# A change to a kernel

A Trainium2 kernel in raw Bass. Each change is traced through the code before it is run; then its result is given, and at the end why.

## The inputs

The reference program's inputs, by name, type and shape:

~~~text
x: float32 [3327, 256]
adj: int32 [3327, 3327]
L0_gnn_W: float32 [256, 256]
L0_gnn_r: float32 [512, 1]
L0_ffn_gate_w: float32 [256, 8]
L0_ffn_gate_b: float32 [8]
L0_ffn_W1: float32 [8, 256, 512]
L0_ffn_b1: float32 [8, 512]
L0_ffn_W2: float32 [8, 512, 256]
L0_ffn_b2: float32 [8, 256]
L1_gnn_weight: float32 [256, 256]
L1_gnn_weight_u: float32 [4, 64, 1]
L1_gnn_weight_v: float32 [4, 64, 1]
L1_gnn_bias: float32 [1, 256]
L1_gnn_proj_w: float32 [256, 256]
L1_gnn_proj_b: float32 [256]
L1_ffn_Wr: float32 [256, 8]
L1_ffn_br: float32 [8]
L1_ffn_ln_g: float32 [8, 256]
L1_ffn_ln_b: float32 [8, 256]
L1_ffn_W1: float32 [8, 256, 1024]
L1_ffn_b1: float32 [8, 1024]
L1_ffn_W2: float32 [8, 1024, 256]
L1_ffn_b2: float32 [8, 256]
~~~

## The kernel

This version passes the check below. Parts that the changes do not touch are left out, as marked.

~~~python
from contextlib import ExitStack
import concourse.bass as bass
from concourse import mybir
ALU = mybir.AluOpType
ACT = mybir.ActivationFunctionType
F32 = mybir.dt.float32
BF16 = mybir.dt.bfloat16
U8 = mybir.dt.uint8
I8 = mybir.dt.int8
U32 = mybir.dt.uint32
F8 = mybir.dt.float8e4
F8W = mybir.dt.float8e5
I32 = mybir.dt.int32
AXX = mybir.AxisListType.X
P = 128
NODES = 3327
T = 26
# ... lines 18 to 36 left out
IDLE_PRODUCTS = 32
IN_VALUES = 6
SIDES = (0, 12, T)
GROUPS = ((0, 12), (12, 21), (21, T))
# ... lines 41 to 44 left out
        self.H = heads
        self.HD = D // heads
        self.B = bins
        self.W = width
        self.NQ = 3 if heads > 1 else 2
        self.blocks = NP // width
        self.tail = NP - self.blocks * width
# ... lines 52 to 54 left out
def program(nc, x_in, adjT, w0T, w0, r0, w1, w1T, uv1, proj_wT, bias1, proj_b1,
# ... lines 56 to 58 left out
    with ctx:
        def sb(name, shape, dt=F32):
            return ctx.enter_context(nc.sbuf_tensor(name, shape, dt))
        def sem(name):
            held.append(nc.alloc_semaphore(name=name))
            return held[-1]
# ... lines 65 to 70 left out
        bank = [ctx.enter_context(nc.psum_tensor(f"bank{i}", [P, 512], F32)) for i in range(8)]
        X = sb("X", [P, T * D])
        arena = sb("arena", [P, ARENA])
        def words(start, n):
            return arena[:, start:start + n]
        mask = words(MASK_AT, MASK_WORDS).bitcast(U8)
        V = words(V_AT, T * VW)
        ident = sb("ident", [P, P])
        zeros = sb("zeros", [P, 512], BF16)
# ... lines 80 to 92 left out
        q_cols = sb("q_cols", [P, 3 * 4 * T])
# ... lines 94 to 123 left out
        def constants_gpsimd(pool):
            pool.memset(ident[:, :], 0.0).then_inc(id_zero, 1)
# ... lines 126 to 128 left out
            pool.memset(zeros[:, :], 0.0).then_inc(const_ready, 1)
# ... lines 130 to 172 left out
        class Attention:
            def __init__(self, L, tag):
# ... lines 175 to 201 left out
                self.ones_row = words(k, P)
# ... lines 203 to 207 left out
                self.qt = words(k, L.NQ * P)
# ... lines 209 to 213 left out
                RW = L.NQ * H * L.W
                self.rows = [words(k + r * RW, RW) for r in range(2)]
                k += 2 * RW
                self.slots = 2 if H > 1 else self.RING
                self.prob = [words(k + s * H * L.W, H * L.W) for s in range(self.slots)]
                k += self.slots * H * L.W
                if H > 1:
                    self.live = [words(k + s * H * L.W // 4, H * L.W // 4).bitcast(U8) for s in range(2)]
# ... lines 222 to 227 stand in the diff
                assert k <= ARENA, (tag, k)
                self.nt = L.W // P
# ... lines 230 to 259 left out
                self.bin_steps = sem(tag + "bin_steps")
                self.edge_ready = sem(tag + "edge_ready")
# ... lines 262 to 267 stand in the diff
                self.exps = sem(tag + "exps")
                self.qt_ready = sem(tag + "qt_ready")
                self.qt_copied = sem(tag + "qt_copied")
# ... lines 271 to 274 left out
                self.rows_loaded = [sem(f"{tag}rows_loaded{s}") for s in range(2)]
# ... lines 276 to 310 left out
            def values_sync(self, sp):
                wc = self.w_cols
                mats = [(w0T, w0, r0), (w1, w1T, uv1)][self.L.H > 1]
# ... lines 314 to 325 left out
            def values_vector(self, v):
                L, H = self.L, self.L.H
                v.memset(self.ones_row[:, :], 1.0).then_inc(self.reach_best, 1)
# ... lines 329 to 376 left out
            def values_scalar(self, a):
                layer_norm_sqrt(a, self)
                with a.Fori(0, PAIRS) as i:
                    for s in range(2):
                        a.wait_ge(self.tp_ready[s], i + 1 + 1)
                        a.wait_ge(self.vp_ready[s], i + 1)
                        a.copy(self.xt[s], bank[s][:, 0:D]).then_inc(self.xt_ready[s], 1)
# ... lines 384 to 464 left out
            def far_vector(self, v):
                H = self.L.H
                st = self.far_steps
                v.tensor_reduce(far[:, :], reach_all[:, 0:2 * H], AXX, ALU.max).then_inc(st, 1)
                v.tensor_tensor(edges[:, 0:H], reach_all[:, 0:H], reach_all[:, H:2 * H], ALU.add).then_inc(st, 1)
                v.wait_ge(st, 2)
                v.tensor_reduce(edges[:, H:H + 1], edges[:, 0:H], AXX, ALU.max).then_inc(st, 1)
                v.wait_ge(st, 3)
                v.scalar_tensor_tensor(out=far[:, :], in0=edges[:, H:H + 1], scalar=QUICK_REACH / QUICK_SPAN,
                                       in1=far[:, :], op0=ALU.mult, op1=ALU.max).then_inc(st, 1)
                v.wait_ge(st, 4)
                v.tensor_scalar(is_far[:, :], far[:, :], QUICK_REACH, None, ALU.is_ge)
            def own_row_tensor(self, pe):
                HT = self.L.H * T
                for s in range(2):
                    pe.wait_ge(self.vp_free[s], PAIRS + 1)
                pe.transpose(bank[0][0:HT, 0:P], s_all[:, HT:2 * HT], ident[:, :]).then_inc(self.own_turned, 1)
            def own_row_scalar(self, a):
                HT = self.L.H * T
                a.wait_ge(self.own_turned, 1)
                a.copy(self.own, bank[0][0:HT, 0:P]).then_inc(self.own_copied, 1)
            def own_row_sync(self, sp):
                HT = self.L.H * T
# ... lines 488 to 490 left out
            def reach_tensor(self, pe):
                H2 = 2 * self.L.H
                pe.wait_ge(self.reach_part, 2)
                pe.transpose(bank[7][0:H2, 0:P], reach[:, 0:H2], ident[:, :]).then_inc(self.reach_turned, 1)
# ... lines 495 to 537 left out
            def rows_vector(self, v):
                L, H, B = self.L, self.L.H, self.L.B
                HB, HT = H * B, H * T
# ... lines 541 to 560 left out
                v.tensor_tensor(m, si, m, ALU.add).then_inc(self.m_steps, 1)
                v.wait_ge(self.m_steps, 1)
                v.scalar_tensor_tensor(out=found[:, 0:HT], in0=m, scalar=SLOPE, in1=m, op0=ALU.mult, op1=ALU.max
                                       ).then_inc(self.m_steps, 1)
                v.wait_ge(self.m_steps, 2)
                v.tensor_tensor(q_cols[:, 0:HT], si, found[:, 0:HT], ALU.subtract).then_inc(self.m_steps, 1)
                v.scalar_tensor_tensor(out=q_cols[:, HT:2 * HT], in0=si, scalar=SLOPE, in1=found[:, 0:HT],
                                       op0=ALU.mult, op1=ALU.subtract).then_inc(self.m_steps, 1)
                for q in range(2):
                    v.wait_ge(self.qt_ready, q + 1)
                    last = v.tensor_copy(self.qt[0:HT, q * P:(q + 1) * P], bank[q][0:HT, 0:P]
                                         ).then_inc(self.qt_copied, 1)
            def rows_scalar(self, a):
                HT = self.L.H * T
                a.activation(d_all[:, 0:HT], s_all[:, 0:HT], ACT.Exp, scale=SLOPE)
                a.wait_ge(self.m_steps, 4)
                a.activation(q_cols[:, HT:2 * HT], q_cols[:, HT:2 * HT], ACT.Exp).then_inc(self.exps, 1)
            def rows_tensor(self, pe):
                HT = self.L.H * T
                pe.wait_ge(self.exps, 1)
                pe.wait_ge(self.cpos_done, 1)
                for q in range(2):
                    pe.transpose(bank[q][0:HT, 0:P], q_cols[:, q * HT:(q + 1) * HT], ident[:, :]
                                 ).then_inc(self.qt_ready, 1)
            def rows_sync(self, sp):
                HT = self.L.H * T
                sp.wait_ge(self.qt_copied, 2)
                sp.dma_start(qd[0:2 * HT, :].rearrange("(q r) p -> r q p", r=HT),
                             self.qt[0:HT, 0:2 * P].rearrange("r (q p) -> r q p", p=P)).then_inc(self.q_stored, 16)
                sp.wait_ge(self.q_stored, 16)
            def group_columns(self, g):
                t0, t1 = GROUPS[g]
                if g == 0:
                    return [bank[5 + (t - t0) // 8][:, at((t - t0) % 8 * 64, 64)] for t in range(t0, t1)]
                return [bank[3 + (t - t0) // 3][:, at(D + 1 + (t - t0) % 3 * 64, 64)] for t in range(t0, t1)]
            def group_count(self, pe, g, c):
                t0 = GROUPS[g][0]
                for n, col in enumerate(self.group_columns(g)):
                    a = c * NP + (t0 + n) * P
# ... lines 600 to 603 left out
            def first_count_tensor(self, pe):
                pe.wait_ge(self.edge_ready, 1)
                for b in (5, 6):
                    pe.matmul(bank[b][:, :], zeros[:, 0:P], zeros[:, :], start=True, stop=True)
# ... lines 608 to 611 left out
                    last = self.group_count(pe, 0, c)
                last.then_inc(self.counted, 1)
# ... lines 614 to 621 stand in the diff
                per = 8 if g == 0 else 3
                first = 5 if g == 0 else 3
# ... lines 624 to 629 left out
            def group_rows(self, v, g):
                t0, t1 = GROUPS[g]
                n, B = t1 - t0, self.L.B
                v.wait_ge(self.cpos_done, self.CPOS[g])
                f, m, si = found[:, t0:t1], m_row[:, t0:t1], s_all[:, T + t0:T + t1]
# ... lines 635 to 639 left out
                v.tensor_tensor(m, si, m, ALU.add).then_inc(self.m_steps, 1)
                v.wait_ge(self.m_steps, 4 * g + 1)
                v.scalar_tensor_tensor(out=f, in0=m, scalar=SLOPE, in1=m, op0=ALU.mult, op1=ALU.max
                                       ).then_inc(self.m_steps, 1)
                v.wait_ge(self.m_steps, 4 * g + 2)
                v.tensor_tensor(q_cols[:, t0:t1], si, f, ALU.subtract).then_inc(self.m_steps, 1)
                v.scalar_tensor_tensor(out=q_cols[:, T + t0:T + t1], in0=si, scalar=SLOPE, in1=f,
                                       op0=ALU.mult, op1=ALU.subtract).then_inc(self.m_steps, 1)
            def first_rows_vector(self, v):
                for k in range(IN_VALUES, PAIRS):
                    first_shift(v, k)
                v.wait_ge(self.counted, 1)
# ... lines 652 to 659 stand in the diff
                a.activation(q_cols[:, T + t0:T + t1], q_cols[:, T + t0:T + t1], ACT.Exp).then_inc(self.exps, 1)
            def first_rows_scalar(self, a):
# ... lines 662 to 667 stand in the diff
                    sp.wait_ge(self.qt_copied, 1)
                    sp.dma_start(qd[0:2 * T, :].rearrange("(q r) p -> r q p", r=T)[t0:t1],
                                 self.qt[0:t1 - t0, 0:2 * P].rearrange("r (q p) -> r q p", p=P)
# ... lines 671 to 673 left out
                sp.wait_ge(self.exps, g + 1)
                for q in range(2):
                    sp.dma_start(qd[q * T + t0:q * T + t1, :].rearrange("t p -> p t"),
                                 q_cols[:, q * T + t0:q * T + t1], allow_slow_non_contiguous=True
                                 ).then_inc(self.q_stored, 16)
                sp.wait_ge(self.q_stored, 16 + 32 * g)
            def single_sync(self, sp):
# ... lines 681 to 687 stand in the diff
                    if b == 7:
                        self.group_sync(sp, 2)
                    sp.wait_ge(self.rows_free[r], b // 2 + 1)
                    sp.dma_start(self.rows[r].rearrange("p (q w) -> p q w", w=L.W)[:, :, 0:w],
                                 q_all[:, b * L.W:b * L.W + w].partition_broadcast(P)).then_inc(self.rows_loaded[r], 16)
            def each_block(self, eng, body):
                with eng.Fori(0, self.L.blocks // 2) as bp:
                    for r in range(2):
                        body(2 * bp + r, bp, r, self.nt)
                body(self.L.blocks, self.L.blocks // 2, 0, self.L.tail // P)
            def attend_sync(self, sp):
                L = self.L
                q_all = qd[0:L.NQ * L.H * T, :].rearrange("(r t) p -> r (t p)", t=T)
                def body(b, bp, r, nt):
                    sp.wait_ge(self.rows_free[r], bp + 1)
                    w = nt * P
                    sp.dma_start(self.rows[r].rearrange("p (q w) -> p q w", w=L.W)[:, :, 0:w],
                                 q_all[:, at(b * L.W, w)].partition_broadcast(P)).then_inc(self.rows_loaded[r], 16)
                self.each_block(sp, body)
            def attend_scalar(self, a):
                L, H = self.L, self.L.H
                def body(b, bp, r, nt):
                    a.wait_ge(self.rows_loaded[r], 16 * (bp + 1))
                    with a.Fori(0, PAIRS) as i:
                        for s in range(2):
                            for h in range(H):
                                a.wait_ge(self.exp_used[h], b * T + 2 * i + s + 1)
                                a.activation(self.exp_bank[h][:, 0:nt * P], self.rows[r][:, h * L.W:h * L.W + nt * P],
# ... lines 716 to 718 left out
            def attend_vector(self, v):
                L, H, W = self.L, self.L.H, self.L.W
                def body(b, bp, r, nt):
                    w = nt * P
                    rows = self.rows[r]
                    with v.Fori(0, PAIRS) as i:
                        for s in range(2):
                            c = 2 * i + s
                            v.wait_ge(self.prob_used[s], b * PAIRS + i + 1)
                            for h in range(H):
                                v.wait_ge(self.exp_ready[h], b * T + c + 1)
                                v.scalar_tensor_tensor(
                                    out=self.prob[s][:, h * W:h * W + w], in0=rows[:, (H + h) * W:(H + h) * W + w],
                                    scalar=d_all[:, at(h * T + c, 1)], in1=self.exp_bank[h][:, 0:w],
                                    op0=ALU.mult, op1=ALU.max).then_inc(self.exp_used[h], 1)
                                v.scalar_tensor_tensor(
                                    out=self.live[s][:, h * W:h * W + w],
                                    in0=rows[:, (2 * H + h) * W:(2 * H + h) * W + w],
                                    scalar=neg_sj[:, at(h * T + c, 1)], in1=mask[:, at(c * NP + b * W, w)],
# ... lines 738 to 740 left out
                            pv = self.prob[s].rearrange("p (h w) -> p h w", w=W)[:, :, 0:w]
                            v.tensor_tensor(pv, pv, self.live[s].rearrange("p (h w) -> p h w", w=W)[:, :, 0:w],
# ... lines 743 to 767 left out
            def attend_tensor(self, pe):
                L, H, W = self.L, self.L.H, self.L.W
                cols = H * (L.HD + 1)
                def body(b, bp, r, nt):
                    pe.wait_ge(self.acc_free, b + 1)
                    for n in range(nt):
                        pe.matmul(bank[n][:, 0:cols], zeros[:, 0:P], zeros[:, 0:cols], start=True, stop=True)
                    with pe.Fori(0, PAIRS) as i:
                        for s in range(2):
                            c = 2 * i + s
                            pe.wait_ge(self.prob_ready[s], b * PAIRS + i + 1)
                            for n in range(nt):
                                for h in range(H):
                                    hw = L.HD + 1
                                    last = pe.matmul(bank[n][:, h * hw:(h + 1) * hw],
                                                     self.prob[s][:, h * W + n * P:h * W + (n + 1) * P],
# ... lines 784 to 787 left out
            RING = 8
            def each_chunk(self, eng, body):
                R = self.RING
                with eng.Fori(0, T // R) as i:
# ... lines 792 to 799 left out
                    o = self.attn_out[:, i * 2 * D:(i + 1) * 2 * D]
                    a.activation(o, o, ACT.Gelu).then_inc(self.out_ready, 1)
# ... lines 802 to 808 stand in the diff
                        a.activation(self.exp_bank[s][:, 0:nt * P], self.rows[r][:, 0:nt * P], ACT.Exp,
                                     bias=s_all[:, at(c, 1)]).then_inc(self.exp_ready[s], 1)
# ... lines 811 to 828 left out
                block_of(8, self.L.tail // P)
# ... lines 830 to 833 left out
            def single_vector(self, v, stat):
                L, W, nt_, R = self.L, self.L.W, self.nt, self.RING
                assert L.blocks == 8 and T == 3 * R + 2
                def larger(b, nt, c, q, i):
# ... lines 838 to 840 left out
                    v.scalar_tensor_tensor(out=self.prob[q][:, 0:w], in0=self.rows[r][:, W:W + w],
                                           scalar=d_all[:, at(c, 1)], in1=self.exp_bank[s][:, 0:w],
                                           op0=ALU.mult, op1=ALU.max).then_inc(self.exp_used[s], 1)
                def masked(b, nt, c, q, i):
                    w, s, used = nt * P, q % 2, b * PAIRS + R // 2 * i + q // 2
                    v.wait_ge(self.exp_used[s], used + 2)
                    v.tensor_tensor(self.prob[q][:, 0:w], self.prob[q][:, 0:w], mask[:, at(c * NP + b * W, w)],
# ... lines 848 to 872 left out
                def block_of(b, nt):
# ... lines 874 to 895 left out
                    with v.Fori(1, n) as i:
# ... lines 897 to 908 left out
                for b in range(L.blocks):
                    block_of(b, nt_)
                block_of(L.blocks, L.tail // P)
# ... lines 912 to 915 left out
                normalise(L.blocks, L.tail // P)
                add_pairs(12, PAIRS)
                stats_of(12, PAIRS)
            def single_tensor(self, pe):
                L = self.L
                def block_of(b, nt):
# ... lines 922 to 925 left out
                    for n in range(nt):
                        pe.matmul(bank[3 * r + n][:, 0:w], zeros[:, 0:P], zeros[:, 0:w], start=True, stop=True)
# ... lines 928 to 942 left out
                    pe.matmul(bank[3 * r][:, 0:64], zeros[:, 0:P], zeros[:, 0:64], start=False, stop=False,
                              skip_group_check=True).then_inc(self.acc_done[r], 1)
                for b in range(L.blocks):
# ... lines 946 to 952 stand in the diff
                    sp.wait_ge(self.x_added, i + 1)
                    sp.dma_start(xd[at(i * 2 * P, 2 * P), :].rearrange("(t p) d -> p t d", p=P),
# ... lines 955 to 957 left out
        class Signed:
            W = 512
            NT = W // P
            BLOCKS = NP // W
            STEP = 4
            STEPS = T // STEP
            HC = 65
            KW = 3 * HC
            def __init__(self, A, tag):
                self.A, self.H = A, A.L.H
                assert self.BLOCKS == 6 and NP - 6 * self.W == self.W // 2 and T == 4 * self.STEPS + 2
                k = WORK_AT
                pw = T * 2 * self.KW // 2
                self.parts = [words(k + s * pw, pw).bitcast(BF16) for s in range(2)]
                k += 2 * pw
# ... lines 973 to 979 stand in the diff
                    self.split.append([words(k, size), words(k + size, size)])
                    k += 2 * size
# ... lines 982 to 984 left out
                self.sums = words(k, self.NT * 2 * self.HC)
                k += self.NT * 2 * self.HC
# ... lines 987 to 990 left out
                self.row_steps = sem(tag + "row_steps")
                self.scale_steps = sem(tag + "scale_steps")
# ... lines 993 to 999 stand in the diff
                self.split_used = [sem(f"{tag}split_used{s}") for s in range(3)]
                self.bank_free = [sem(f"{tag}bank_free{r}") for r in range(2)]
                self.fold_steps = sem(tag + "fold_steps")
                self.waited = {e: sem(tag + "waited_" + e) for e in ("a", "dve", "pe")}
                start_at_one.extend(self.row_used + [self.pos_ready, self.parts_ready] + self.neg_ready + self.split_used + self.bank_free)
            def each_block(self, eng, body):
                with eng.Fori(0, self.BLOCKS // 2) as j:
                    for r in range(2):
                        body(j, r, self.NT)
                body(self.BLOCKS // 2, 0, self.NT // 2)
            def row_sync(self, sp):
                H = self.H
                flat = qd.rearrange("r p -> (r p)")
                with sp.Fori(0, H) as h:
                    def body(j, r, nt):
                        sp.wait_ge(self.row_used[r], h * (4 - r) + j + 1)
                        sp.dma_start(self.row[r][:, 0:nt * P],
                                     flat[at(((2 * H + h) * T) * P + (2 * j + r) * self.W, nt * P)]
                                     .partition_broadcast(P)).then_inc(self.row_loaded[r], 16)
                    self.each_block(sp, body)
            def sign_scalar(self, a):
                H, W = self.H, self.W
# ... lines 1022 to 1024 left out
                a.activation(q_cols[:, 0:2 * H * T], q_cols[:, 0:2 * H * T], ACT.Exp).then_inc(self.exp_ready, 1)
                a.activation(self.steep_sj, s_all[:, 0:H * T], ACT.Copy, scale=STEEP).then_inc(self.steep_ready, 1)
                a.wait_ge(self.steep_ready, 1)
                for h in range(H):
                    def body(j, r, nt, h=h):
# ... lines 1030 to 1040 stand in the diff
                                                    self.row[r][:, 0:nt * P], ACT.Sigmoid, scale=STEEP,
                                                    bias=self.steep_sj[:, h * T + c + q:h * T + c + q + 1],
                                                    saturate=False)
                            last.then_inc(self.sign_ready[slot], 1)
# ... lines 1045 to 1052 stand in the diff
                c0 = group * self.STEP
                f = self.scaled.rearrange("p (k c x) -> p k c x", k=2, c=self.STEP)[:, :, 0:chunks, :]
                out_ = self.parts[h % 2][:, at(c0 * 2 * self.KW, chunks * 2 * self.KW)].rearrange(
                    "p (c k g x) -> p k c g x", c=chunks, k=2, g=3)
                return c0, h * 7 + group, f, out_
            def part_scale(self, v, h, group, chunks):
# ... lines 1059 to 1062 left out
                for kind, e in enumerate((self.exp_sj, d_all)):
                    last = v.tensor_tensor(f[:, kind, :, :], vals,
# ... lines 1065 to 1067 left out
            def part_round(self, v, h, group, chunks, g):
                _, nth, f, out_ = self.part_views(h, group, chunks)
                v.wait_ge(self.scale_steps, nth * 4 + 2 * g + 1)
                v.tensor_copy(out_[:, :, :, g, :], f).then_inc(self.scale_steps, 1)
            def part_rest(self, v, h, group, chunks):
                _, nth, f, out_ = self.part_views(h, group, chunks)
                v.wait_ge(self.scale_steps, nth * 4 + 2)
                v.tensor_tensor(f, f, out_[:, :, :, 0, :], ALU.subtract).then_inc(self.scale_steps, 1)
            def part_low(self, v, h, group, chunks):
                _, nth, f, out_ = self.part_views(h, group, chunks)
# ... lines 1078 to 1086 left out
            def split_vector(self, v):
                H, W, NT, HC = self.H, self.W, self.NT, self.HC
                HT, st = H * T, self.row_steps
                si, top, low = s_all[:, HT:2 * HT], m_row[:, 0:HT], found[:, 0:HT]
                for h in range(H):
                    v.tensor_scalar(top[:, h * T:(h + 1) * T], si[:, h * T:(h + 1) * T], reach_all[:, h:h + 1], None,
                                    ALU.add).then_inc(st, 1)
                v.wait_ge(st, H)
                v.scalar_tensor_tensor(out=low, in0=top, scalar=SLOPE, in1=top, op0=ALU.mult, op1=ALU.max
                                       ).then_inc(st, 1)
                v.wait_ge(st, H + 1)
                v.tensor_tensor(q_cols[:, 0:HT], si, low, ALU.subtract).then_inc(st, 1)
                v.scalar_tensor_tensor(out=q_cols[:, HT:2 * HT], in0=si, scalar=SLOPE, in1=low, op0=ALU.mult,
                                       op1=ALU.subtract).then_inc(st, 1)
# ... lines 1101 to 1104 left out
                def step(b, k, c, chunks, nt, sslot, sn, slot, n_slot, nth):
                    w = nt * P // 4
                    def ring(t):
                        return t.bitcast(U32).rearrange("p (q w) -> p q w", w=W // 4)[:, 0:chunks, 0:w]
                    m = m32[:, at(c * NW, chunks * NW)].rearrange("p (q w) -> p q w", w=NW)[:, :, at(k * (W // 4), w)]
                    sg = ring(self.sign[sslot])
                    pos, neg = (ring(t) for t in self.split[slot])
                    v.wait_ge(self.sign_ready[sslot], sn + 1)
                    v.wait_ge(self.split_used[slot], n_slot + 1)
                    v.scalar_tensor_tensor(out=pos, in0=sg, scalar=1, in1=m, op0=ALU.logical_shift_left,
                                           op1=ALU.bitwise_and).then_inc(self.pos_ready, 1)
                    v.scalar_tensor_tensor(out=neg, in0=sg, scalar=0x08080808, in1=m, op0=ALU.bitwise_xor,
                                           op1=ALU.bitwise_and).then_inc(self.neg_ready[slot], 1)
# ... lines 1118 to 1120 left out
                def fold_sum(first, last, h, k, j, r, nt):
                    if first == 0:
                        v.wait_ge(self.split_used[2], h * 7 + k + 2)
                    for n in range(first, min(last, nt)):
                        done = v.tensor_reduce(self.sums[:, n * 2 * HC:(n + 1) * 2 * HC]
                                               .rearrange("p (k x) -> p k x", k=2),
                                               bank[r * NT + n][:, 0:6 * HC]
                                               .rearrange("p (k g x) -> p k x g", k=2, g=3), AXX, ALU.add)
                        if n == nt - 1:
                            done.then_inc(st_, 1)
                            v.wait_ge(st_, (h * 7 + k) * 7 + 1)
                            v.sem_inc(self.bank_free[r], 1)
                def fold_scale(h, k, j, r, nt):
                    ac = q_cols[:, 0:2 * H * T].rearrange("p (k q) -> p q k", k=2)[:, at(h * T + k * NT, nt), :]
# ... lines 1135 to 1153 left out
                def fold_out(h, k, j, r, nt):
                    base = (h * 7 + k) * 7
                    xh = X[:, at(k * NT * D, nt * D)].rearrange("p (n d) -> p n d", d=D)[:, :, at(h * 64, 64)]
# ... lines 1157 to 1160 left out
                def fold(*block):
                    fold_sum(0, 4, *block)
                    for f in (fold_scale, fold_kinds, fold_den, fold_inverse, fold_norm, fold_out):
                        f(*block)
                def first_block():
                    for c in range(2):
                        step(0, 0, 4 * c, 4, NT, c, 0, c, 0, c)
                        self.scale_group(v, 0, 1 + c, 4)
                    for c in range(2):
                        step(0, 0, 8 + 4 * c, 4, NT, c, 1, c, 1, 2 + c)
                        self.scale_group(v, 0, 3 + c, 4)
# ... lines 1172 to 1186 stand in the diff
                    fold_kinds(*earlier)
# ... lines 1188 to 1194 stand in the diff
                    fold_norm(*earlier)
                    step(b, k, 20, 4, nt, 1, b * 3 + 2, 1, b * 3 + 2, b * 7 + 5)
# ... lines 1197 to 1218 stand in the diff
                    for p in range(2):
# ... lines 1220 to 1226 stand in the diff
                                pe.wait_ge(self.pos_ready, b * 7 + st + 2)
                                pe.wait_ge(self.neg_ready[slot], nth + 2)
                                pe.sem_inc(self.waited["pe"], 1)
                                for q in range(4 if st < self.STEPS else 2):
                                    c = st * 4 + q
# ... lines 1232 to 1238 stand in the diff
                                last.then_inc(self.split_used[slot], 1)
                        self.each_block(pe, body)
        class Experts:
            def __init__(self, hidden, tag, weights_at, scratch_at, second_norm):
                self.HID, self.tag, self.second_norm = hidden, tag, second_norm
# ... lines 1244 to 1346 left out
                self.exps = sem(tag + "exps")
# ... lines 1348 to 1402 left out
            def route_vector(self, v):
# ... lines 1404 to 1406 left out
                def step(ins):
                    n[0] += 1
                    ins.then_inc(r, 1)
                    v.wait_ge(r, n[0])
# ... lines 1411 to 1433 left out
                def spread(a):
# ... lines 1435 to 1455 left out
                v.wait_ge(self.exps, 2)
# ... lines 1457 to 1525 left out
            def route_scalar(self, a):
                layer_norm_sqrt(a, self)
                if self.second_norm:
                    a.wait_ge(self.var_ready, 2)
                    a.activation(self.scale_x, self.scale_x, ACT.Sqrt).then_inc(self.sd_ready, 1)
                def turned(i):
                    for s in range(2):
                        a.wait_ge(self.tp_ready[s], i + 2)
                        a.copy(self.xt[s], bank[s][:, 0:D]).then_inc(self.xt_ready[s], 1)
# ... lines 1535 to 1540 left out
                with a.Fori(0, 3) as i:
                    turned(i)
                if self.second_norm:
                    a.wait_ge(self.x_spilled, 16)
                a.wait_ge(self.scales_ready, 1)
                with a.Fori(3, PAIRS) as i:
                    turned(i)
                    scaled(i - 3)
                with a.Fori(PAIRS - 3, PAIRS) as i:
                    scaled(i)
                a.wait_ge(self.picked, 3)
                a.activation(self.posx, self.posx, ACT.Exp).then_inc(self.exps, 1)
                a.activation(self.e2, self.e2, ACT.Exp).then_inc(self.exps, 1)
            def route_tensor(self, pe):
                pe.wait_ge(self.loaded, 32)
                def turn(i, s):
                    pe.wait_ge(self.xn_ready[s], i + 2)
                    pe.wait_ge(self.xt_ready[s], i + 1)
                    for k in range(KC):
                        last = pe.transpose(bank[s][:, k * P:(k + 1) * P], self.xn[s][:, k * P:(k + 1) * P],
                                            ident[:, :])
                    last.then_inc(self.tp_ready[s], 1)
                def logits_of(i, s):
                    pe.wait_ge(self.xt_ready[s], i + 2)
                    for k in range(KC):
                        last = pe.matmul(bank[2][:, at((2 * i + s) * E, E)], self.xt[s][:, k * P:(k + 1) * P],
                                         self.gate[:, k * E:(k + 1) * E], start=(k == 0), stop=(k == KC - 1))
                    last.then_inc(self.lg_done, 1)
# ... lines 1569 to 1575 stand in the diff
                    for s in range(2):
                        turn(i + s, 1 - s)
# ... lines 1578 to 1585 left out
                pe.matmul(bank[5][:, 0:2 * SLOT_TILES], zeros[:, 0:P], zeros[:, 0:2 * SLOT_TILES],
# ... lines 1587 to 1598 left out
            def tiles_sync(self, sp, w1m, b1m, b2m):
# ... lines 1600 to 1605 left out
                if not self.second_norm:
                    sp.dma_start(self.b1, b1m).then_inc(self.b_loaded, 16)
                sp.dma_start(self.b2, b2m.partition_broadcast(P)).then_inc(self.b_loaded, 16)
                with sp.Fori(0, RUN_TILES // 2 - 1) as i:
# ... lines 1610 to 1636 left out
            def tiles_tensor(self, pe):
                HID, HC = self.HID, self.HC
# ... lines 1639 to 1684 left out
            def tiles_scalar(self, a):
                HC = self.HC
                def keep_x(g, s):
                    if not self.second_norm:
                        a.copy(self.rxt[s], bank[4][:, 0:D]).then_inc(self.xgt_ready[s], 1)
# ... lines 1690 to 1737 left out
        def layer_norm_stats(v, sems, nth=1, done=False):
# ... lines 1739 to 1744 left out
            st = stats[:, :].rearrange("p (t k) -> p t k", k=6)
            half_sum, half_diff, m2 = mv[:, 0:T], mv[:, T:2 * T], mv[:, 2 * T:3 * T]
            v.tensor_tensor(half_sum, st[:, :, 1], st[:, :, 4], ALU.add).then_inc(sems.aggr, 1)
            v.tensor_tensor(half_diff, st[:, :, 1], st[:, :, 4], ALU.subtract).then_inc(sems.aggr, 1)
            v.tensor_tensor(m2, st[:, :, 2], st[:, :, 5], ALU.add).then_inc(sems.aggr, 1)
# ... lines 1750 to 1770 left out
        with nc.Block() as block:
            @block.sync
            def _(sp):
# ... lines 1774 to 1776 left out
            def _(a):
                A0.values_sync(a)
            @block.tensor
            def _(pe):
                give_ones(pe, a0_ones[1::2])
            @block.gpsimd
            def _(pool):
# ... lines 1784 to 1786 left out
        with nc.Block() as block:
            @block.sync
            def _(sp):
                give_ones(sp, x0_ones)
                for t in (xs, xd, out):
                    sp.dma_start(t[NP:NP + P, :], zeros[:, :].bitcast(F32)).then_inc(spare_clean, 16)
# ... lines 1793 to 1796 left out
            def _(pool):
# ... lines 1798 to 1803 left out
            def _(v):
# ... lines 1805 to 1811 left out
            def _(a):
# ... lines 1813 to 1816 left out
            def _(pe):
# ... lines 1818 to 1822 left out
        def experts_blocks(X_, totals, next_ones, gate_w, gate_b, w1m, b1m, w2m, b2m, ln=None):
            with nc.Block() as block:
                @block.sync
                def _(sp):
                    X_.route_sync(sp, gate_w, gate_b, b1m, w2m, totals[0], ln)
                @block.gpsimd
                def _(pool):
                    X_.route_gpsimd(pool)
                @block.vector
                def _(v):
                    X_.route_vector(v)
                @block.scalar
                def _(a):
                    X_.route_scalar(a)
                @block.tensor
                def _(pe):
                    X_.route_tensor(pe)
            with nc.Block() as block:
                @block.sync
                def _(sp):
# ... lines 1843 to 1845 left out
                def _(pool):
                    X_.tiles_gpsimd(pool, totals)
                @block.vector
                def _(v):
                    X_.tiles_vector(v)
                @block.scalar
                def _(a):
                    X_.tiles_scalar(a)
                @block.tensor
                def _(pe):
# ... lines 1856 to 1864 left out
        with nc.Block() as block:
            @block.sync
            def _(sp):
# ... lines 1868 to 1871 left out
            def _(v):
# ... lines 1873 to 1877 left out
            def _(a):
# ... lines 1879 to 1883 left out
            def _(pe):
# ... lines 1885 to 1891 left out
        with nc.Block() as block:
            @block.sync
            def _(sp):
# ... lines 1895 to 1901 left out
            def _(v):
# ... lines 1903 to 1910 left out
            def _(a):
# ... lines 1912 to 1918 left out
            def _(pe):
                with pe.If(pe.value_load(is_far[0:1, 0:1], min_val=0, max_val=1) > 0):
                    A1.count_tensor(pe)
                    A1.rows_tensor(pe)
                    pe.wait_ge(A1.qt_copied, 2)
# ... lines 1924 to 1928 left out
def kernel(x, adj, L0_gnn_W, L0_gnn_r, L0_ffn_gate_w, L0_ffn_gate_b, L0_ffn_W1, L0_ffn_b1, L0_ffn_W2, L0_ffn_b2,
# ... lines 1930 to 1942 left out
    r0 = np.asarray(L0_gnn_r).reshape(2, D)
# ... lines 1944 to 1982 left out
~~~

## The check

Each version is built for the chip and then run in the instruction-level simulator with its race detector on. The run must end, and the outputs must be finite and agree with the reference within bounds. A version can fail by a data race, a semaphore race, a deadlock, NaN or inf, wrong values, a read of memory that it has not written, or a refusal by the build. The simulator fills memory that was never written with NaN and refuses most reads of bytes that still belong to an earlier tile. The race detector takes semaphore waits and drains, with what follows from them, as order. Queue order serves between TensorE's matmuls and transposes, except in the row-tile case below; on another engine it does not order a compute instruction's write after an earlier compute instruction's read, whatever the distance. It also counts as data races, when nothing orders them, two engines on one PSUM bank and 32-partition quadrant, reads included; two matmuls from different row tiles of one tiling mode into one bank and quadrant; and two Pool instructions in which different Q7 cores both read or both write the same 16 partitions, the cores being counted from each operand's start partition. A wait on an engine's compute instruction covers its earlier compute instructions. Most reads of SBUF or PSUM bytes last written under another tensor's name are refused, padding included.

## Change 1, to the kernel above

~~~diff
--- before.py
+++ after.py
@@ -222,6 +222,7 @@
                     k += 2 * H * L.W // 4
                 else:
                     self.attn_out = words(k, T * D)
+                    self.spread = [words(k + q * L.W, L.W) for q in range(2)]
                     k += T * D
                     self.exp_spare = words(k, 1)
                     k += 1
@@ -262,6 +263,9 @@
                 self.above_ready = sem(tag + "above_ready")
                 self.cpos_done = sem(tag + "cpos_done")
                 self.counted = sem(tag + "counted")
+                self.spread_diag = sem(tag + "spread_diag")
+                self.spread_done = sem(tag + "spread_done")
+                self.row_kept = sem(tag + "row_kept")
                 self.found_done = sem(tag + "found_done")
                 self.top_done = sem(tag + "top_done")
                 self.m_steps = sem(tag + "m_steps")
@@ -614,8 +618,12 @@
                 pe.wait_ge(self.exps, 1)
                 t0, t1 = GROUPS[0]
                 for q in range(2):
-                    pe.transpose(bank[7][0:t1 - t0, q * P:(q + 1) * P], q_cols[:, q * T + t0:q * T + t1], ident[:, :]
+                    pe.transpose(bank[4][0:t1 - t0, q * P:(q + 1) * P], q_cols[:, q * T + t0:q * T + t1], ident[:, :]
                                  ).then_inc(self.qt_ready, 1)
+                for q in range(2):
+                    pe.wait_ge(self.spread_diag, q + 1)
+                    pe.matmul(bank[6 + q][:, 0:self.nt * P], self.ones_row, self.spread[q], start=True, stop=True
+                              ).then_inc(self.spread_done, 1)
             def group_found(self, v, g):
                 t0, t1 = GROUPS[g]
                 n, B = t1 - t0, self.L.B
@@ -652,8 +660,20 @@
                 self.group_found(v, 0)
                 self.group_rows(v, 0)
                 t0, t1 = GROUPS[0]
+                for q in range(2):
+                    if q == 0:
+                        v.wait_ge(self.m_steps, 4)
+                    else:
+                        v.wait_ge(self.exps, 1)
+                    for n in range(self.nt):
+                        last = v.tensor_scalar(self.spread[q][:, n * P:(n + 1) * P], ident[:, :],
+                                               q_cols[:, q * T + n:q * T + n + 1], None, ALU.mult)
+                    last.then_inc(self.spread_diag, 1)
+                v.wait_ge(self.spread_done, 2)
+                v.tensor_copy(self.rows[0][:, self.L.W:2 * self.L.W], bank[7][:, 0:self.L.W]).then_inc(self.row_kept, 1)
                 v.wait_ge(self.qt_ready, 2)
-                v.tensor_copy(self.qt[0:t1 - t0, 0:2 * P], bank[7][0:t1 - t0, 0:2 * P]).then_inc(self.qt_copied, 1)
+                v.tensor_copy(self.qt[0:t1 - t0, 0:2 * P], bank[4][0:t1 - t0, 0:2 * P]).then_inc(self.qt_copied, 1)
+                v.wait_ge(self.row_kept, 2)
             def group_scalar(self, a, g):
                 t0, t1 = GROUPS[g]
                 a.wait_ge(self.m_steps, 4 * g + 4)
@@ -662,6 +682,9 @@
                 a.wait_ge(self.reach_part, 2)
                 a.activation(d_all[:, 0:T], s_all[:, 0:T], ACT.Exp, scale=SLOPE)
                 self.group_scalar(a, 0)
+                a.wait_ge(self.spread_done, 1)
+                a.copy(self.rows[0][:, 0:self.L.W], bank[6][:, 0:self.L.W]).then_inc(self.row_kept, 1)
+                a.wait_ge(self.row_kept, 2)
             def group_sync(self, sp, g):
                 t0, t1 = GROUPS[g]
                 if g == 0:
@@ -681,7 +704,7 @@
                 L = self.L
                 q_all = qd[0:2 * T, :].rearrange("(r t) p -> r (t p)", t=T)
                 self.group_sync(sp, 0)
-                for b in range(L.blocks + 1):
+                for b in range(1, L.blocks + 1):
                     r, w = b % 2, L.W if b < L.blocks else L.tail
                     if b == 4:
                         self.group_sync(sp, 1)
@@ -802,7 +825,8 @@
             def single_scalar(self, a):
                 def block_of(b, nt):
                     r = b % 2
-                    a.wait_ge(self.rows_loaded[r], 16 * (b // 2 + 1))
+                    if b > 0:
+                        a.wait_ge(self.rows_loaded[r], 16 * ((b + 1) // 2))
                     def chunk(c, q, i):
                         s, used = q % 2, b * PAIRS + self.RING // 2 * i + q // 2
                         a.wait_ge(self.exp_used[s], used + 1)
@@ -946,7 +970,7 @@
                     block_of(b, self.nt)
                 block_of(L.blocks, L.tail // P)
                 pe.wait_ge(self.banks_free[1], L.blocks // 2 + 1)
-                with pe.Fori(0, IDLE_PRODUCTS):
+                for _ in range(IDLE_PRODUCTS):
                     pe.matmul(bank[5][:, :], zeros[:, 0:P], zeros[:, :], start=True, stop=True)
             def gelu_sync(self, sp):
                 with sp.Fori(0, PAIRS) as i:
@@ -973,7 +997,7 @@
                 self.row = [words(k + r * self.W, self.W) for r in range(2)]
                 k += 2 * self.W
                 sw = self.STEP * self.W // 4
-                self.sign = [words(k + s * sw, sw) for s in range(2)]
+                self.sign = [words(k + s * sw, sw) for s in range(2)] + [zeros]
                 k += 2 * sw
                 self.split = []
                 for size in (sw, sw, sw // 2):
@@ -993,7 +1017,7 @@
                 self.parts_ready = sem(tag + "parts_ready")
                 self.row_loaded = [sem(f"{tag}row_loaded{r}") for r in range(2)]
                 self.row_used = [sem(f"{tag}row_used{r}") for r in range(2)]
-                self.sign_ready = [sem(f"{tag}sign_ready{s}") for s in range(2)]
+                self.sign_ready = [sem(f"{tag}sign_ready{s}") for s in range(3)]
                 self.pos_ready = sem(tag + "pos_ready")
                 self.steep_ready = sem(tag + "steep_ready")
                 self.neg_ready = [sem(f"{tag}neg_ready{s}") for s in range(3)]
@@ -1030,11 +1054,7 @@
                         b = h * 7 + 2 * j + r
                         def step(st, chunks, slot):
                             c = 4 * st
-                            if st == 0:
-                                a.wait_ge(self.neg_ready[2], b + 1)
-                            else:
-                                a.wait_ge(self.neg_ready[slot], b * 3 + st // 2 + 1)
-                            a.wait_ge(self.pos_ready, b * 7 + max(st - 1, 0) + 1)
+                            a.wait_ge(self.neg_ready[slot], (b if slot == 2 else b * 3 + st // 2) + 1)
                             a.sem_inc(self.waited["a"], 1)
                             for q in range(chunks):
                                 last = a.activation(self.sign[slot].bitcast(F8W)[:, q * W:q * W + nt * P],
@@ -1045,8 +1065,8 @@
                         a.wait_ge(self.row_loaded[r], (h * (4 - r) + j + 1) * 16)
                         for st in range(self.STEPS):
                             step(st, 4, st % 2)
-                        step(self.STEPS, 2, 0)
-                        a.wait_ge(self.sign_ready[0], b * 4 + 4)
+                        step(self.STEPS, 2, 2)
+                        a.wait_ge(self.sign_ready[2], b + 1)
                         a.sem_inc(self.row_used[r], 1)
                     self.each_block(a, body)
             def part_views(self, h, group, chunks):
@@ -1172,15 +1192,15 @@
                     for c in range(2):
                         step(0, 0, 16 + 4 * c, 4, NT, c, 2, c, 2, 4 + c)
                         self.scale_group(v, 0, 5 + c, 4 - 2 * c)
-                    step(0, 0, T - 2, 2, NT, 0, 3, 2, 0, 6)
+                    step(0, 0, T - 2, 2, NT, 2, 0, 2, 0, 6)
                     self.scale_group(v, 1, 0, 4)
                 def block_(h, k, nt, earlier):
                     b = h * 7 + k
                     part = (v, h + 1, k, 4 if nt == NT else 2) if h + 1 < H else None
-                    step(b, k, 0, 4, nt, 0, b * 4, 0, b * 3, b * 7)
+                    step(b, k, 0, 4, nt, 0, b * 3, 0, b * 3, b * 7)
                     step(b, k, 4, 4, nt, 1, b * 3, 1, b * 3, b * 7 + 1)
                     fold_sum(0, 2, *earlier)
-                    step(b, k, 8, 4, nt, 0, b * 4 + 1, 0, b * 3 + 1, b * 7 + 2)
+                    step(b, k, 8, 4, nt, 0, b * 3 + 1, 0, b * 3 + 1, b * 7 + 2)
                     fold_sum(2, 4, *earlier)
                     fold_scale(*earlier)
                     step(b, k, 12, 4, nt, 1, b * 3 + 1, 1, b * 3 + 1, b * 7 + 3)
@@ -1188,7 +1208,7 @@
                     if part:
                         self.part_scale(*part)
                     fold_den(*earlier)
-                    step(b, k, 16, 4, nt, 0, b * 4 + 2, 0, b * 3 + 2, b * 7 + 4)
+                    step(b, k, 16, 4, nt, 0, b * 3 + 2, 0, b * 3 + 2, b * 7 + 4)
                     fold_inverse(*earlier)
                     if part:
                         self.part_round(*part, 0)
@@ -1197,22 +1217,24 @@
                     if part:
                         self.part_rest(*part)
                     fold_out(*earlier)
-                    step(b, k, T - 2, 2, nt, 0, b * 4 + 3, 2, b, b * 7 + 6)
+                    step(b, k, T - 2, 2, nt, 2, b, 2, b, b * 7 + 6)
                     if part:
                         self.part_round(*part, 1)
                         self.part_low(*part)
                 for h in range(H):
-                    tail = (6, 3, 0, NT // 2)
+                    r0, r1 = h % 2, 1 - h % 2
                     if h == 0:
                         first_block()
                     else:
-                        block_(h, 0, NT, (h - 1, *tail))
+                        block_(h, 0, NT, (h - 1, 6, 3, r1, NT // 2))
                     with v.Fori(0, 2) as j:
-                        block_(h, 2 * j + 1, NT, (h, 2 * j, j, 0, NT))
-                        block_(h, 2 * j + 2, NT, (h, 2 * j + 1, j, 1, NT))
-                    block_(h, 5, NT, (h, 4, 2, 0, NT))
-                    block_(h, 6, NT // 2, (h, 5, 2, 1, NT))
-                fold(H - 1, *tail)
+                        block_(h, 2 * j + 1, NT, (h, 2 * j, j, r0, NT))
+                        block_(h, 2 * j + 2, NT, (h, 2 * j + 1, j, r1, NT))
+                    block_(h, 5, NT, (h, 4, 2, r0, NT))
+                    block_(h, 6, NT // 2, (h, 5, 2, r1, NT))
+                fold(H - 1, 6, 3, (H - 1) % 2, NT // 2)
+                v.wait_ge(self.neg_ready[2], H * 7 + 1)
+                v.memset(zeros[:, :].bitcast(F32), 0.0)
             def products_tensor(self, pe):
                 H, W, NT, KW = self.H, self.W, self.NT, self.KW
                 with pe.Fori(0, H // 2) as hp:
@@ -1220,7 +1242,8 @@
                         h = 2 * hp + p
                         def body(j, r, nt):
                             b = h * 7 + 2 * j + r
-                            pe.wait_ge(self.bank_free[r], h * (4 - r) + j + 1)
+                            rb = (p + r) % 2
+                            pe.wait_ge(self.bank_free[rb], 7 * hp + (0, 0, 3, 4)[2 * p + r] + j + 1)
                             for st in range(self.STEPS + 1):
                                 slot, nth = (st % 2, b * 3 + st // 2) if st < self.STEPS else (2, b)
                                 pe.wait_ge(self.parts_ready, h * 7 + st + 2)
@@ -1232,7 +1255,7 @@
                                     for n in range(nt):
                                         for kind in range(2):
                                             last = pe.matmul(
-                                                bank[r * NT + n][:, kind * KW:(kind + 1) * KW],
+                                                bank[rb * NT + n][:, kind * KW:(kind + 1) * KW],
                                                 self.split[slot][kind].bitcast(F8)[:, q * W + n * P:q * W + (n + 1) * P],
                                                 self.parts[p][:, (2 * c + kind) * KW:(2 * c + kind + 1) * KW],
                                                 start=(c == 0 and kind == 0), stop=False, skip_group_check=True)
@@ -1569,7 +1592,7 @@
                     idle_product()
                 def idle_product():
                     pe.matmul(bank[6][:, :], zeros[:, 0:P], zeros[:, :], start=True, stop=True)
-                with pe.Fori(0, IDLE_PRODUCTS if self.second_norm else 4):
+                for _ in range(48 if self.second_norm else 12):
                     idle_product()
                 turn(0, 0)
                 with pe.Fori(0, PAIRS - 1) as i:
~~~

### Trace

1. Hunks in order.
   - `self.spread`: two views of `L.W` words laid over `attn_out`.
   - Three new semaphores per Attention: `spread_diag`, `spread_done`, `row_kept`.
   - PE: the group 0 transposes move from bank 7 to bank 4, and two products go into banks 6 and 7.
   - Vector: builds the diagonals, copies bank 7 to `rows[0]`, and copies `qt` from bank 4.
   - Scalar: copies bank 6 to `rows[0]`.
   - `single_sync` starts at block 1, and the `rows_loaded` wait in `single_scalar` changes.
   - Idle products in bank 5 are unrolled.
   - `Signed`: `sign[2]` is `zeros`, there is a third `sign_ready`, scalar waits are reduced, and `sn` values are renumbered.
   - Fold banks alternate across heads, `zeros` is restored at the end, and the `bank_free` waits and bank indices on PE change.
   - Route idle products in bank 6 become 48 or 12, unrolled.

2. Sizes. `L.blocks == 8` and banks `3 * r + n` give W = 384, nt = 3, tail = 3328 - 3072 = 256. The two spreads take 768 words, well inside the `T * D` words of `attn_out`. One product writes 384 fp32 = 1536 bytes, inside one 2 KiB bank. `ident`, the `q_cols` pointer column and the output are fp32 in SBUF, legal for VectorE. `ones_row` is memset on all 128 partitions.

3. Value of the new row. `spread[q][:, n*P:(n+1)*P]` is ident times column `q*T+n`. With ones as the stationary operand, output column n*128+p on every partition is `q_cols[p, q*T+n]`. The DMA it replaces read `(r t) p -> r (t p)`, columns 0:384 of row q, so tiles 0 to 2 in the same order. The values match.

4. Are `q_cols` complete when the diagonals read them? `group_rows` makes four `m_steps` increments for g = 0, the last two being the two `q_cols` writes. q = 0 waits for 4. q = 1 waits `exps >= 1`, posted by the in-place Exp. The q = 0 reads touch columns 0..2, while Exp rewrites T..T+11. Closed.

5. Is there a cycle? Scalar needs `m_steps` 4, then posts `exps`. PE needs `exps` 1, transposes, then needs `spread_diag` 1 and 2. Vector posts 1 without `exps` and 2 after it. Scalar copies after `spread_done` 1 and vector after 2. Both then wait `row_kept >= 2`, which needs both of the only two increments. There is no cycle, and no wait that either increment alone can meet.

6. Banks 6 and 7. Group 0's 12 counts lie in banks 5 and 6, read by vector in `group_found(v, 0)`. PE writes bank 6 only after `spread_diag` 1, a later vector instruction, so those reads are covered. Scalar reads bank 6 while PE may write bank 7, a different bank. The accumulators take banks 0 to 5, which leaves 6 and 7 for `exp_bank`. Scalar's first Exp into them follows `row_kept` 2, covering both copies. Closed.

7. Bank 4. Its transposes wait for `exps`, which follows vector and scalar work. Vector reads it after `qt_ready` 2. Could PE's zeroing for block 1 (banks 3, 4, 5) overtake that read? Block 0's PE products consume `prob` tiles that vector makes after the copy in its queue, and PE reaches block 1 after them. The waits inside `block_of` are in lines 922 to 942, left out; the printed order agrees. The group 1 counts in banks 3 to 5 sit at column `D + 1` on, beside an odd block's accumulator, so they belong to r = 1 blocks.

8. `rows[0]`. For block 0 scalar reads 0:W, which it wrote itself, and vector reads W:2W, also its own write, each after the `row_kept` wait. This is a real wait; the Trainium skill's VectorE page says that the per-op DRAIN does not make a same-engine read-after-write safe. SP's next write into `rows[0]` is b = 2, waiting `rows_free[0] >= 2`: the initial one plus block 0's release. `rows_loaded` waits:
   - b = 1 waits 16 on r = 1.
   - b = 2 waits 16 on r = 0, the first load there.
   - b = 4 waits 32.
   - b = 7 waits 64, after 1, 3, 5, 7.
   - b = 8 waits 64, after 2, 4, 6, 8.
   
   All are exact.

9. `attn_out` reuse. PE reads the spreads, and vector waits `spread_done` 2 before it goes on to `single_vector`. Whether an earlier phase overlays that arena range is in left-out lines.

10. Sign slots. `zeros` is 512 bf16 = 1024 bytes. Slot 2 holds 2 chunks of 512 bytes = 1024, and the U32 view is [P, 256] split as 2 by 128. The fit is exact. Slots 0 and 1 are written at st 0, 2, 4 and 1, 3, 5, three times a block. Vector's `sn` for slot 0 is b*3, b*3+1, b*3+2 at c = 0, 8, 16. Slot 2 uses b once, and `first_block` gives 2, 0. These agree with scalar.

11. Is the dropped `pos_ready` wait needed? Before writing the slot scalar waits `neg_ready[slot]` at b*3+st//2+1 or b+1. With the initial one, that means every earlier use is finished. The neg instruction follows pos on vector, and a wait on it covers pos. Block 0, st 0 waits 1; block 3, st 4 waits 12, after 11 uses; block 6, slot 2 waits 7, after 6 uses. `waited["a"]` still gets one increment per step. `row_used` waits `sign_ready[2] >= b + 1`, the last reader of the row. Closed.

12. Who else needs `zeros` during this? `products_tensor` opens its banks with `start=(c == 0 and kind == 0)` and names no zeros in its printed lines. PE's `If` is the first thing in its block, and the attend path that does use zeros is the other arm. At the end vector waits `neg_ready[2] >= H*7+1`, exactly 1 + 7H, so its own last reads and scalar's writes are finished, then memsets 256 F32 words, the whole tensor. The expert blocks come later. The name remains `zeros`, so no other-name read arises.

13. `zeros` is a tensor rather than a slice, and `.bitcast` is called on it directly, whereas elsewhere it is `zeros[:, :].bitcast`. No printed line shows whether the bare tensor offers that; it stays a small build risk.

14. Bank alternation. PE uses `rb = (p + r) % 2`, the parity of b = 14hp+7p+2j+r. Earlier uses of that parity number floor(b/2) = 7hp + j + floor((7p+r)/2), with offsets 0, 0, 3, 4, which is the tuple. The +1 is the initial token. Checks: h = 0, k = 0 waits 1; h = 1, k = 0 (b = 7, bank group 1) waits 4, after blocks 1, 3, 5; h = 1, k = 6 (b = 13) waits 7; h = 2, k = 0 (b = 14, group 0) waits 8.

15. Folds. For head h even blocks use r0 = h%2 and odd ones r1. The previous head's block 6 has bank (h-1)%2 = r1, which is passed. The last fold uses (H-1)%2. `fold_sum` both reads `bank[r*NT+n]` and frees `bank_free[r]`, so the parities stay paired. PE at block b needs the fold of b-2, which vector issues during b-1 without needing block b. No cycle. At a head change PE fills the other group while block 6 is folded, so no bank is shared.

16. Parts buffers. Vector rewrites `parts[(h+1)%2]` in head h after `fold_sum` of (h-1, 6), which waits `split_used[2]` for that block. PE's last reads are covered, and the new rotation does not weaken this.

17. Idle products. Bank 5 is written after `banks_free[1] >= 5`, one plus four odd blocks. The route ones repeat the same PE write more times. No semaphore is involved.

18. Seven semaphores are added: three for each Attention and one in Signed. The Trainium skill gives 256 per core; the total cannot be formed from the printed lines.

19. No fault follows from the printed code. Remaining risks are the semaphore total, the bare `.bitcast`, and arena overlays in left-out lines. The riskiest new access is scalar writing signs into `zeros`, later read as zeros by PE; `v.wait_ge(self.neg_ready[2], H * 7 + 1)` followed by the memset closes it. The forecast is a pass.

Verdict before the run: it passes the check (chance of passing: 75 in 100).

### Result

The version passed the check. It also gave the right result on a Trainium2 chip.

## Why change 1 passed

A near version failed with a data race:

~~~text
RaceCondition: Single-core race (core 0)
READ(q_cols) without proper synchronization with prior op WRITE(q_cols) which is DVE instruction #146, but this READ is only synchronized with DVE instructions through #145.
Prior Instruction I-684 : DVE TensorTensor wait:S[a0_m_steps]>=2 out=[dt.float32@q_cols_set:[[312, 128], [1, 12]]] in=[dt.float32@s_all_set+26:[[208, 128], [1, 12]], dt.float32@found_set:[[104, 128], [1, 12]]] op=AluOpType.subtract  update:S[a0_m_steps]++1
[cut]
~~~

From that version to this one:

~~~diff
--- before.py
+++ after.py
@@ -662,5 +662,7 @@
                 t0, t1 = GROUPS[0]
                 for q in range(2):
-                    if q == 1:
+                    if q == 0:
+                        v.wait_ge(self.m_steps, 4)
+                    else:
                         v.wait_ge(self.exps, 1)
                     for n in range(self.nt):
~~~

The easiest place to break is the first diagonal. In `group_rows`, `v.tensor_tensor(q_cols[:, t0:t1], si, f, ALU.subtract)` writes columns 0 to 11. The new `tensor_scalar` then reads columns 0 to 2 of them as `[P, 1]` scalars on the same engine. That subtract posts the third `m_steps` increment, and `v.wait_ge(self.m_steps, 4)` covers it and the fourth. For q = 1, `v.wait_ge(self.exps, 1)` covers the in-place Exp.

The near version has no wait for q = 0. Its message names DVE #146, the subtract into `q_cols` with 12 columns, itself waiting `a0_m_steps` >= 2, and a read synchronized only through #145. The message cuts off the reader; likely it is that first `tensor_scalar`, since the differing lines change only its order.

The deciding rule is that queue order on the Vector engine does not make a same-engine read-after-write safe. The message applies it, and the skill's VectorE page states it, for a pointer scalar too. That page also says one intervening DVE op removed the stale read in its measurement. Here the `scalar_tensor_tensor` stands between the two, so harm on a chip from the near version is unclear and not run.

The trace in hindsight. The forecast was right. Step 4 decided it: it counts four `m_steps` increments for g = 0, with the last two being the `q_cols` writes, and rests q = 0 on the wait for 4. The recounts hold: waits of 12 and 7 in step 11, 1, 4, 7 and 8 in step 14, and seven new semaphores in step 18.

Steps 7 and 9 leaned on left-out lines; step 6 inferred where `exp_bank` lies, and step 12 took the `attend_tensor` arm as the other one. The pass settles step 13's doubt about `.bitcast` on bare `zeros` and step 18's semaphore total. It also shows that the checker met no conflict from laying `spread` over `attn_out`.

To carry over. When a change adds a Vector instruction that reads, as a per-partition scalar, columns that Vector instructions just ahead of it write, count the producer's increments and find a wait that reaches the last needed one; queue order does not serve.
